# A change to a kernel

A Trainium2 kernel in Tile. Each change is traced through the code before it is run; then its result is given, and at the end why.

## The inputs

The reference program's inputs, by name, type and shape:

~~~text
x: float32 [12500, 128]
src: int32 [212500]
dst: int32 [212500]
edge_weight: float32 [212500]
L0_gnn_W1: float32 [128, 128]
L0_gnn_att_src1: float32 [4, 32]
L0_gnn_att_dst1: float32 [4, 32]
L0_gnn_bias1: float32 [128]
L0_gnn_W2: float32 [128, 128]
L0_gnn_att_src2: float32 [4, 32]
L0_gnn_att_dst2: float32 [4, 32]
L0_gnn_bias2: float32 [128]
L1_gnn_Wm: float32 [257, 128]
L1_gnn_bm: float32 [128]
L1_gnn_W1: float32 [256, 128]
L1_gnn_b1: float32 [128]
L1_gnn_W2: float32 [128, 128]
L1_gnn_b2: float32 [128]
~~~

## The kernel

This version passes the check below.

~~~python
from contextlib import ExitStack
import numpy as np
import concourse.bass as bass
import concourse.tile as tile
from concourse import mybir
from concourse._compat import with_exitstack
from concourse.bass import ds
F32 = mybir.dt.float32
I32 = mybir.dt.int32
BF = mybir.dt.bfloat16
AF = mybir.ActivationFunctionType
ALU = mybir.AluOpType
PSUM = bass.MemoryType.PSUM
DRAM = bass.MemoryType.DRAM
P = 128
N = 12500
E = 212500
H = 4
C = 32
T = 16
S = T * P
Q = 2024
NW = -(-E // Q)
NT = -(-N // P) + 1
NPAD = NT * P
FRONT = P
EPAD = FRONT + E + S + 2 * T
TAIL = 20000
BIG = 1.0e30
ROW = P + 2 * H
GROUPS = [1, 2, 4, 8, 15, 15, 15, 15, 15, 15]
@with_exitstack
def body(ctx, tc, xT, xpad, src, dst, ew, W1, W1T, att, bias1, W2, W2T, bias2, Wm, bm, Wu, b1, Wo, b2, out):
    nc = tc.nc
    assert sum(GROUPS) == NW
    cst = ctx.enter_context(tc.tile_pool(name="cst", bufs=1))
    res = ctx.enter_context(tc.tile_pool(name="res", bufs=1))
    gp = ctx.enter_context(tc.tile_pool(name="gp", bufs=4))
    b2p = ctx.enter_context(tc.tile_pool(name="b2p", bufs=2))
    b3p = ctx.enter_context(tc.tile_pool(name="b3p", bufs=3))
    dp = ctx.enter_context(tc.tile_pool(name="dp", bufs=1, space=DRAM))
    ps = ctx.enter_context(tc.tile_pool(name="ps", bufs=2, space=PSUM))
    ps1 = ctx.enter_context(tc.tile_pool(name="ps1", bufs=1, space=PSUM))
    tab1 = dp.tile([NPAD, ROW], F32, name="tab1")
    tab2 = dp.tile([NPAD, ROW], F32, name="tab2")
    ytab = dp.tile([NPAD, P], F32, name="ytab")
    zctab = dp.tile([NPAD, 2 * P], F32, name="zctab")
    iota1 = cst.tile([P, P], F32, name="iota1")
    nc.gpsimd.iota(iota1, pattern=[[1, P]], base=1, channel_multiplier=0,
                   allow_small_or_imprecise_dtypes=True)
    pcol = cst.tile([P, 1], F32, name="pcol")
    nc.gpsimd.iota(pcol, pattern=[[0, 1]], base=1, channel_multiplier=1,
                   allow_small_or_imprecise_dtypes=True)
    qcol = cst.tile([P, 1], F32, name="qcol")
    nc.gpsimd.iota(qcol, pattern=[[0, 1]], base=0, channel_multiplier=Q,
                   allow_small_or_imprecise_dtypes=True)
    ident = cst.tile([P, P], F32, name="ident")
    nc.vector.tensor_scalar(ident, iota1, pcol, None, op0=ALU.is_equal)
    iotab = cst.tile([P, P], BF, name="iotab")
    nc.vector.tensor_copy(iotab, iota1)
    identb = cst.tile([P, P], BF, name="identb")
    nc.vector.tensor_copy(identb, ident)
    ones = cst.tile([P, 1], F32, name="ones")
    nc.vector.memset(ones, 1.0)
    zrow = cst.tile([P, 2 * P], F32, name="zrow")
    nc.vector.memset(zrow, 0.0)
    for k in range(2):
        rows = slice(NPAD - (k + 1) * P, NPAD - k * P)
        nc.scalar.dma_start(tab2[rows, :], zrow[:, :ROW])
        nc.scalar.dma_start(ytab[rows, :], zrow[:, :P])
        nc.scalar.dma_start(zctab[rows, :], zrow)
    look = cst.tile([NW, P + 1], I32, name="look")
    nc.sync.dma_start(look, bass.AP(tensor=dst.tensor, offset=dst.offset + FRONT - P,
                                    ap=[[Q, NW], [1, P + 1]]))
    nz = cst.tile([NW, 1], F32, name="nz")
    nc.vector.tensor_scalar(nz, pcol[:NW], 1.0, None, op0=ALU.is_gt)
    nwf = cst.tile([NW, 1], F32, name="nwf")
    nc.vector.tensor_tensor(nwf, look[:, P:P + 1], nz, op=ALU.mult)
    same = cst.tile([NW, P], F32, name="same")
    nc.vector.tensor_tensor(same, look[:, :P], look[:, P:P + 1].to_broadcast([NW, P]), op=ALU.is_equal)
    delta = cst.tile([NW, 1], F32, name="delta")
    nc.vector.tensor_reduce(delta, same, axis=mybir.AxisListType.X, op=ALU.add)
    wreg = cst.tile([NW, 2], I32, name="wreg")
    nc.vector.tensor_copy(wreg[:, 0:1], nwf)
    nc.vector.tensor_tensor(wreg[:, 1:2], qcol[:NW], delta, op=ALU.subtract)
    nwm1 = cst.tile([NW, 1], F32, name="nwm1")
    nc.vector.tensor_scalar(nwm1, nwf, -1.0, None, op0=ALU.add)
    pnb = ps1.tile([P, 512], F32, name="pnb", tag="acc")
    nc.tensor.matmul(pnb[:, :NW], nwm1.to_broadcast([NW, P]), ident[:NW, :NW], start=True, stop=True)
    nbc = cst.tile([P, NW], F32, name="nbc")
    nc.vector.tensor_copy(nbc, pnb[:, :NW])
    def reg(w, i, lo, hi, after):
        if w == 0:
            return 0
        with ExitStack() as st:
            if after is not None:
                st.enter_context(tc.issue_after(after.ins))
            return nc.sync.value_load(wreg[w:w + 1, i:i + 1], min_val=lo, max_val=hi)
    stored = []
    fetched = []
    def node_reg(w):
        return reg(w, 0, 0, N - 1, stored[-2] if len(stored) > 1 else None)
    def base_reg(w):
        return reg(w, 1, w * Q - P, w * Q, fetched[-3] if len(fetched) > 2 else None)
    def wtile(name, ap, shape):
        t = cst.tile(shape, F32, name=name)
        nc.scalar.dma_start(t, ap)
        return t
    w1e = cst.tile([P, ROW], F32, name="w1e")
    nc.scalar.dma_start(w1e[:, :P], W1)
    w2e = cst.tile([P, ROW], F32, name="w2e")
    nc.scalar.dma_start(w2e[:, :P], W2)
    w1t = wtile("w1t", W1T, [P, P])
    w2t = wtile("w2t", W2T, [P, P])
    attc = wtile("attc", att.rearrange("k p -> p k"), [P, 4])
    bmask = cst.tile([P, H], F32, name="bmask")
    nc.vector.memset(bmask, 0.0)
    for h in range(H):
        nc.vector.memset(bmask[h * C:(h + 1) * C, h:h + 1], 1.0)
    for wt, we, k in ((w1t, w1e, 0), (w2t, w2e, 2)):
        amat = cst.tile([P, 2, H], F32, name=f"amat{k}")
        for i in range(2):
            nc.vector.tensor_scalar(amat[:, i, :], bmask, attc[:, k + i:k + i + 1], None, op0=ALU.mult)
        pa = ps1.tile([P, 512], F32, name="pa", tag="fin")
        nc.tensor.matmul(pa[:, :2 * H], wt, amat.rearrange("p a h -> p (a h)"), start=True, stop=True)
        nc.vector.tensor_copy(we[:, P:], pa[:, :2 * H])
    def brow(name, ap, n=P):
        t = cst.tile([P, n], F32, name=name)
        nc.scalar.dma_start(t, bass.AP(tensor=ap.tensor, offset=ap.offset, ap=[[0, P], [1, n]]))
        return t
    CH = 11
    KT = NT // CH
    for ci in range(CH):
        xc = b2p.tile([P, KT * P], F32, name="xc")
        nc.sync.dma_start(xc, xT[:, ci * KT * P:(ci + 1) * KT * P])
        st = b2p.tile([P, KT, ROW], F32, name="st")
        for g in range(0, KT, 3):
            m = min(3, KT - g)
            pt = ps.tile([P, 512], F32, name="pt", tag="rt")
            for k in range(m):
                nc.tensor.matmul(pt[:, k * ROW:(k + 1) * ROW], xc[:, (g + k) * P:(g + k + 1) * P], w1e,
                                 start=True, stop=True)
            if (g // 3) % 2 == 0:
                nc.scalar.activation(st[:, g:g + m, :].rearrange("p k r -> p (k r)"), pt[:, :m * ROW], AF.Copy)
            else:
                nc.vector.tensor_copy(st[:, g:g + m, :].rearrange("p k r -> p (k r)"), pt[:, :m * ROW])
        nc.sync.dma_start(tab1[ci * KT * P:(ci + 1) * KT * P, :].rearrange("(k p) r -> p k r", p=P), st)
    bias1b = brow("bias1b", bias1)
    bias2b = brow("bias2b", bias2)
    bmb = brow("bmb", bm)
    b2b = brow("b2b", b2)
    wwb = brow("wwb", Wm[2 * P:2 * P + 1, :])
    wsd = cst.tile([P, 2, P], F32, name="wsd")
    nc.scalar.dma_start(wsd[:, 0, :], Wm[P:2 * P, :])
    nc.scalar.dma_start(wsd[:, 1, :], Wm[0:P, :])
    wu = cst.tile([P, 2, P], F32, name="wu")
    nc.scalar.dma_start(wu, Wu.rearrange("(k p) f -> p k f", p=P))
    wo = wtile("wo", Wo, [P, P])
    b1c = wtile("b1c", b1.rearrange("(p o) -> p o", o=1), [P, 1])
    srcs = res.tile([P, NW, T], I32, name="srcs")
    ews = res.tile([P, NW, T], F32, name="ews")
    dl1 = res.tile([P, NW, T], F32, name="dl1")
    dle = res.tile([P, NW, T], F32, name="dle")
    neg = res.tile([P, NW, T], F32, name="neg")
    isend = res.tile([P, NW, T], F32, name="isend")
    leadn = res.tile([P, NW, T], F32, name="leadn")
    neg64 = res.tile([P, NW, H, T], F32, name="neg64")
    dlc = res.tile([P, NW], F32, name="dlc")
    def prep(w0, k):
        d18 = b2p.tile([P, max(GROUPS), T + 2], I32, name="d18")
        for i in range(k):
            r = base_reg(w0 + i)
            nc.sync.dma_start(srcs[:, w0 + i, :], bass.AP(
                tensor=src.tensor, offset=src.offset + FRONT + r, ap=[[T, P], [1, T]]))
            nc.sync.dma_start(d18[:, i, :], bass.AP(
                tensor=dst.tensor, offset=dst.offset + FRONT - 1 + r, ap=[[T, P], [1, T + 2]]))
            fetched.append(nc.sync.dma_start(ews[:, w0 + i, :], bass.AP(
                tensor=ew.tensor, offset=ew.offset + FRONT + r, ap=[[T, P], [1, T]])))
        d = d18[:, :k]
        cur, prv, nxt = d[:, :, 1:T + 1], d[:, :, 0:T], d[:, :, 2:T + 2]
        ws = slice(w0, w0 + k)
        shp = [P, k, T]
        nc.vector.tensor_tensor(dl1[:, ws], cur, nbc[:, ws, None].to_broadcast(shp), op=ALU.subtract)
        nc.vector.tensor_tensor(isend[:, ws], cur, nxt, op=ALU.not_equal)
        nc.vector.tensor_tensor(dle[:, ws], dl1[:, ws], isend[:, ws], op=ALU.mult)
        nc.vector.tensor_tensor(neg[:, ws], cur, prv, op=ALU.is_equal)
        nc.vector.tensor_scalar(neg[:, ws], neg[:, ws], -1.0, BIG, op0=ALU.add, op1=ALU.mult)
        nc.vector.memset(neg[:, ws, 0:1], -BIG)
        lead = b2p.tile([P, max(GROUPS), T], F32, name="lead")[:, :k]
        nc.vector.tensor_tensor(lead, cur, d[:, :, 0:1].to_broadcast(shp), op=ALU.is_equal)
        nc.vector.tensor_scalar(leadn[:, ws], lead, -1.0, BIG, op0=ALU.add, op1=ALU.mult)
        for h in range(H):
            nc.scalar.activation(neg64[:, ws, h, :], neg[:, ws], AF.Copy)
        u = b2p.tile([P, max(GROUPS)], F32, name="u")[:, :k]
        nc.vector.scalar_tensor_tensor(u, isend[:, ws, T - 1], -1.0, lead[:, :, T - 1],
                                       op0=ALU.add, op1=ALU.mult)
        nc.vector.scalar_tensor_tensor(u, u, 1.0, lead[:, :, 0], op0=ALU.add, op1=ALU.mult)
        nc.vector.tensor_tensor(dlc[:, ws], u, dl1[:, ws, 0], op=ALU.mult)
    csm = []
    csl = []
    for i in range(2):
        t = cst.tile([H, P + 1], F32, name=f"csm{i}")
        nc.vector.memset(t[:, 0:1], -BIG)
        csm.append(t)
        t = cst.tile([P, P + 1], F32, name=f"csl{i}")
        nc.vector.memset(t[:, 0:1], -BIG)
        csl.append(t)
    def gather(g, table, w, n):
        for t in range(T):
            nc.gpsimd.indirect_dma_start(
                out=g[:, t, :n], out_offset=None, in_=table,
                in_offset=bass.IndirectOffsetOnAxis(ap=srcs[:, w, t:t + 1], axis=0))
    def split(parts, x, shape):
        rest = b2p.tile(shape, F32, name="rest", tag=f"rest{shape[1]}")
        nc.vector.tensor_copy(parts[0], x)
        nc.vector.tensor_tensor(rest, x, parts[0], op=ALU.subtract)
        nc.vector.tensor_copy(parts[1], rest)
        nc.vector.tensor_tensor(parts[2], rest, parts[1], op=ALU.subtract)
    def onehot(name, labels, k, dtype=F32):
        r = b2p.tile([P, k, P], dtype, name=name, tag=name)
        nc.vector.tensor_tensor(r, iota1[:, None, :].to_broadcast([P, k, P]),
                                labels.to_broadcast([P, k, P]), op=ALU.is_equal)
        return r
    def rstd_of(var):
        lv = b2p.tile([P, 1], F32, name="lv")
        nc.vector.tensor_scalar(lv, var, 1e-5, None, op0=ALU.add)
        ln = b2p.tile([P, 1], F32, name="ln")
        nc.scalar.activation(ln, lv, AF.Ln)
        r0 = b2p.tile([P, 1], F32, name="r0")
        nc.scalar.activation(r0, ln, AF.Exp, scale=-0.5)
        a = b2p.tile([P, 1], F32, name="nr")
        nc.vector.tensor_tensor(a, r0, r0, op=ALU.mult)
        nc.vector.scalar_tensor_tensor(a, a, -0.5, lv, op0=ALU.mult, op1=ALU.mult)
        nc.vector.scalar_tensor_tensor(a, a, 1.5, r0, op0=ALU.add, op1=ALU.mult)
        return a
    def layernorm(o, r):
        st6 = b2p.tile([P, 6], F32, name="st6")
        nc.vector.bn_stats(st6, r)
        mv = b2p.tile([P, 2], F32, name="mv")
        nc.vector.bn_aggr(mv, st6)
        rs = rstd_of(mv[:, 1:2])
        nc.vector.tensor_scalar(o, r, mv[:, 0:1], rs, op0=ALU.subtract, op1=ALU.mult)
    def transposed(x, name, func=AF.Copy):
        pt = ps1.tile([P, 512], F32, name="p" + name, tag="fin")
        nc.tensor.transpose(pt[:, :P], x, ident)
        o = b2p.tile([P, P], F32, name=name)
        nc.scalar.activation(o, pt[:, :P], func)
        return o
    def gat(layer, w, table, biasb):
        g = gp.tile([P, T, ROW], F32, name="g")
        gather(g, table, w, ROW)
        nr = node_reg(w)
        hn = b3p.tile([P, ROW], F32, name="hn")
        nc.sync.dma_start(hn, table[ds(nr, P), :])
        rb = onehot("rb", dl1[:, w, :, None], T, BF)
        rt = b2p.tile([P, T, P], BF, name="rt")
        for q in range(0, T, 8):
            pt = ps.tile([P, 8, P], BF, name="ptr", tag="rt")
            for t in range(8):
                nc.tensor.transpose(pt[:, t, :], rb[:, q + t, :], identb)
            nc.scalar.activation(rt[:, q:q + 8, :].rearrange("p t e -> p (t e)"),
                                 pt.rearrange("p t e -> p (t e)"), AF.Copy)
        r = b2p.tile([P, T, P], F32, name="r")
        nc.scalar.activation(r.rearrange("p t e -> p (t e)"), rb.rearrange("p t e -> p (t e)"), AF.Copy)
        ad3 = b2p.tile([P, 3, H], BF, name="ad3")
        split([ad3[:, k, :] for k in range(3)], hn[:, P + H:P + 2 * H], [P, H])
        z0 = b2p.tile([P, H], F32, name="z0")
        nc.vector.tensor_tensor(z0, hn[:, P:P + H], hn[:, P + H:P + 2 * H], op=ALU.add)
        es = b2p.tile([P, H], F32, name="es")
        nc.vector.scalar_tensor_tensor(es, z0, 0.2, z0, op0=ALU.mult, op1=ALU.max)
        p1 = ps.tile([P, T, 3 * H], F32, name="p1", tag="pe")
        for t in range(T):
            nc.tensor.matmul(p1[:, t, :], rt[:, t, :], ad3.rearrange("p k h -> p (k h)"), start=True, stop=True)
        z = b2p.tile([P, H, T], F32, name="z")
        nc.vector.tensor_reduce(z.rearrange("p h t -> p t h"), p1.rearrange("p t (k h) -> p t h k", k=3),
                                axis=mybir.AxisListType.X, op=ALU.add)
        nc.vector.tensor_tensor(z, z, g[:, :, P:P + H].rearrange("p t h -> p h t"), op=ALU.add)
        e = b2p.tile([P, H, T], F32, name="e")
        zf, ef = z.rearrange("p h t -> p (h t)"), e.rearrange("p h t -> p (h t)")
        nc.vector.scalar_tensor_tensor(ef, zf, 0.2, zf, op0=ALU.mult, op1=ALU.max)
        f = b2p.tile([P, H, T], F32, name="f")
        nc.vector.tensor_tensor_scan(f.rearrange("p h t -> p (h t)"),
                                     neg64[:, w].rearrange("p h t -> p (h t)"), ef, -BIG,
                                     op0=ALU.add, op1=ALU.max)
        sm = ps.tile([P, 4, P], F32, name="sm", tag="sm")
        nc.tensor.transpose(sm[:H, 0, :], leadn[:, w, T - 1:T].to_broadcast([P, H]), ident)
        pas = b2p.tile([H, P], F32, name="pas")
        nc.scalar.activation(pas, sm[:H, 0, :], AF.Copy)
        nc.tensor.transpose(sm[:H, 1, :], f[:, :, T - 1], ident)
        cs = csm[w % 2]
        nc.vector.tensor_tensor_scan(cs[:, 1:], pas, sm[:H, 1, :], -BIG, op0=ALU.add, op1=ALU.max)
        nc.tensor.transpose(sm[:, 2, :H], cs[:, :P], ident[:H, :H])
        t1 = b2p.tile([P, H, T], F32, name="t1")
        nc.vector.tensor_tensor(t1, sm[:, 2, :H, None].to_broadcast([P, H, T]),
                                leadn[:, w, None, :].to_broadcast([P, H, T]), op=ALU.add)
        nc.vector.tensor_tensor(t1, t1, f, op=ALU.max)
        nc.vector.tensor_tensor(t1, t1, isend[:, w, None, :].to_broadcast([P, H, T]), op=ALU.mult)
        fe = b2p.tile([P, T, 3 * H + 1], BF, name="fe")
        split([fe[:, :, k * H:(k + 1) * H].rearrange("p t h -> p h t") for k in range(3)], t1, [P, H, T])
        nc.scalar.activation(fe[:, :, 3 * H], isend[:, w], AF.Copy)
        for t in range(T):
            nc.tensor.matmul(sm[:, 3, :3 * H + 1], rb[:, t, :], fe[:, t, :], start=(t == 0), stop=(t == T - 1),
                             skip_group_check=True)
        hb = b2p.tile([P, 1], F32, name="hb")
        nc.vector.tensor_scalar(hb, sm[:, 3, 3 * H:3 * H + 1], -1.0, BIG, op0=ALU.add, op1=ALU.mult)
        mx = b2p.tile([P, H], F32, name="mx")
        nc.vector.tensor_reduce(mx, sm[:, 3, :3 * H].rearrange("p (k h) -> p h k", k=3),
                                axis=mybir.AxisListType.X, op=ALU.add)
        nc.vector.scalar_tensor_tensor(mx, mx, hb, es, op0=ALU.add, op1=ALU.max)
        mx3 = b2p.tile([P, 3, H], BF, name="mx3")
        split([mx3[:, k, :] for k in range(3)], mx, [P, H])
        p2 = ps.tile([P, T, 3 * H], F32, name="p2", tag="pe")
        for t in range(T):
            nc.tensor.matmul(p2[:, t, :], rt[:, t, :], mx3.rearrange("p k h -> p (k h)"), start=True, stop=True)
        p2v = b2p.tile([P, H, T], F32, name="p2v")
        nc.vector.tensor_reduce(p2v.rearrange("p h t -> p t h"), p2.rearrange("p t (k h) -> p t h k", k=3),
                                axis=mybir.AxisListType.X, op=ALU.add)
        d = b2p.tile([P, H, T], F32, name="d")
        nc.vector.tensor_tensor(d, e, p2v, op=ALU.min)
        nc.vector.tensor_tensor(d, d, p2v, op=ALU.subtract)
        nc.scalar.activation(g[:, :, P:P + H], d.rearrange("p h t -> p t h"), AF.Exp)
        gh = g[:, :, :P].rearrange("p t (h c) -> p t h c", h=H)
        nc.vector.tensor_tensor(gh, gh, g[:, :, P:P + H, None].to_broadcast([P, T, H, C]), op=ALU.mult)
        acc = ps1.tile([P, 512], F32, name="acc", tag="acc")
        for t in range(T):
            nc.tensor.matmul(acc[:, :P + H], r[:, t, :], g[:, t, :P + H], start=(t == 0), stop=(t == T - 1))
        wself = b2p.tile([P, H], F32, name="wself")
        nc.vector.tensor_tensor(wself, es, mx, op=ALU.subtract)
        nc.scalar.activation(wself, wself, AF.Exp)
        den = b2p.tile([P, H], F32, name="den")
        nc.vector.scalar_tensor_tensor(den, acc[:, P:P + H], 1e-16, wself, op0=ALU.add, op1=ALU.add)
        nc.vector.reciprocal(den, den)
        o = b2p.tile([P, P], F32, name="o")
        oh = o.rearrange("p (h c) -> p h c", h=H)
        nc.vector.tensor_tensor(oh, hn[:, :P].rearrange("p (h c) -> p h c", h=H),
                                wself[:, :, None].to_broadcast([P, H, C]), op=ALU.mult)
        nc.vector.tensor_tensor(o, acc[:, :P], o, op=ALU.add)
        nc.vector.tensor_tensor(oh, oh, den[:, :, None].to_broadcast([P, H, C]), op=ALU.mult)
        nc.vector.tensor_tensor(o, o, biasb, op=ALU.add)
        pf = None
        if layer == 1:
            ot = transposed(o, "ot", AF.Relu)
            pf = ps1.tile([P, 512], F32, name="pf", tag="fin")
            nc.tensor.matmul(pf[:, :ROW], ot, w2e, start=True, stop=True)
            row = b2p.tile([P, ROW], F32, name="row")
            nc.scalar.activation(row, pf[:, :ROW], AF.Copy)
            stored.append(nc.sync.dma_start(tab2[ds(nr, P), :], row))
        else:
            xn = b2p.tile([P, P], F32, name="xn")
            nc.sync.dma_start(xn, xpad[ds(nr, P), :])
            nc.vector.scalar_tensor_tensor(o, o, 0.0, xn, op0=ALU.max, op1=ALU.add)
            zc = b2p.tile([P, 2, P], F32, name="zc")
            layernorm(zc[:, 0, :], o)
            zt = transposed(zc[:, 0, :], "zt")
            pf = ps1.tile([P, 512], F32, name="pf", tag="fin")
            nc.tensor.matmul(pf[:, :2 * P], zt, wsd.rearrange("p k f -> p (k f)"), start=True, stop=True)
            yr = b2p.tile([P, P], F32, name="yr")
            nc.scalar.activation(yr, pf[:, :P], AF.Copy)
            nc.vector.tensor_tensor(zc[:, 1, :], pf[:, P:2 * P], bmb, op=ALU.add)
            nc.sync.dma_start(ytab[ds(nr, P), :], yr)
            stored.append(nc.sync.dma_start(zctab[ds(nr, P), :], zc.rearrange("p k f -> p (k f)")))
    def sage(w):
        g = gp.tile([P, T, ROW], F32, name="g")
        gather(g, ytab, w, P)
        nr = node_reg(w)
        nc.vector.memset(g[:, :, P:P + 1], 1.0)
        zc = b3p.tile([P, 2, P], F32, name="zcl")
        nc.sync.dma_start(zc.rearrange("p k f -> p (k f)"), zctab[ds(nr, P), :])
        re = onehot("r", dle[:, w, :, None], T)
        rc = onehot("rc", dlc[:, w:w + 1, None], 1)
        pm = ps.tile([P, 4, P], F32, name="pm", tag="rt")
        nc.tensor.matmul(pm[:, 0, :], leadn[:, w, T - 1:T].to_broadcast([P, P]), ident, start=True, stop=True)
        pas = b2p.tile([P, P], F32, name="pasl")
        nc.scalar.activation(pas, pm[:, 0, :], AF.Copy)
        zt = transposed(zc[:, 0, :], "ztl")
        for t in range(T):
            nc.vector.scalar_tensor_tensor(g[:, t, :P], wwb, ews[:, w, t:t + 1], g[:, t, :P],
                                           op0=ALU.mult, op1=ALU.add)
            if t:
                nc.vector.scalar_tensor_tensor(g[:, t, :P], g[:, t - 1, :P], neg[:, w, t:t + 1], g[:, t, :P],
                                               op0=ALU.add, op1=ALU.max)
        acc = ps1.tile([P, 512], F32, name="acc", tag="acc")
        for t in range(T):
            nc.tensor.matmul(acc[:, :P + 1], re[:, t, :], g[:, t, :P + 1], start=(t == 0), stop=(t == T - 1))
        pc = ps.tile([P, 4, P], F32, name="pc", tag="sm")
        nc.tensor.transpose(pc[:, 0, :], g[:, T - 1, :P], ident)
        cs = csl[w % 2]
        nc.vector.tensor_tensor_scan(cs[:, 1:], pas, pc[:, 0, :], -BIG, op0=ALU.add, op1=ALU.max)
        nc.tensor.transpose(pc[:, 1, :], cs[:, :P], ident)
        ci = b2p.tile([P, P], F32, name="ci")
        nc.scalar.activation(ci, pc[:, 1, :], AF.Copy)
        nc.tensor.matmul(pc[:, 2, :], rc[:, 0, :], ci, start=True, stop=True)
        pk = ps.tile([P, T, 3 * H], F32, name="pk", tag="pe")
        pkf = pk.rearrange("p t h -> p (t h)")
        nc.tensor.matmul(pkf[:, 0:1], rc[:, 0, :], ones, start=True, stop=True)
        hb = b2p.tile([P, 2], F32, name="hbl")
        nc.vector.tensor_scalar(hb[:, 0:1], pkf[:, 0:1], -1.0, BIG, op0=ALU.add, op1=ALU.mult)
        nc.vector.tensor_copy(hb[:, 1:2], acc[:, P:P + 1])
        a = b2p.tile([P, P], F32, name="a")
        nc.scalar.activation(a, acc[:, :P], AF.Copy)
        nc.vector.scalar_tensor_tensor(a, pc[:, 2, :], hb[:, 0:1], a, op0=ALU.add, op1=ALU.max)
        nc.vector.scalar_tensor_tensor(a, zc[:, 1, :], hb[:, 1:2], a, op0=ALU.mult, op1=ALU.add)
        at = transposed(a, "at")
        ph = ps1.tile([P, 512], F32, name="ph", tag="fin")
        nc.tensor.matmul(ph[:, :P], wu[:, 0, :], zt, start=True, stop=False)
        nc.tensor.matmul(ph[:, :P], wu[:, 1, :], at, start=False, stop=True)
        ht = b2p.tile([P, P], F32, name="ht")
        nc.scalar.activation(ht, ph[:, :P], AF.Relu, bias=b1c)
        po = ps1.tile([P, 512], F32, name="po", tag="fin")
        nc.tensor.matmul(po[:, :P], ht, wo, start=True, stop=True)
        rr = b2p.tile([P, P], F32, name="rr")
        nc.vector.tensor_tensor(rr, po[:, :P], b2b, op=ALU.add)
        nc.vector.tensor_tensor(rr, rr, zc[:, 0, :], op=ALU.add)
        layernorm(rr, rr)
        stored.append(nc.sync.dma_start(out[ds(nr, P), :], rr))
    w0 = 0
    starts = []
    for k in GROUPS:
        starts.append((w0, k))
        w0 += k
    prep(*starts[0])
    prep(*starts[1])
    for gi, (w0, k) in enumerate(starts):
        if gi + 2 < len(starts):
            prep(*starts[gi + 2])
        for w in range(w0, w0 + k):
            gat(1, w, tab1, bias1b)
    for w in range(NW):
        gat(2, w, tab2, bias2b)
    for w in range(NW):
        sage(w)
def kernel(x, src, dst, edge_weight, L0_gnn_W1, L0_gnn_att_src1, L0_gnn_att_dst1, L0_gnn_bias1, L0_gnn_W2,
           L0_gnn_att_src2, L0_gnn_att_dst2, L0_gnn_bias2, L1_gnn_Wm, L1_gnn_bm, L1_gnn_W1, L1_gnn_b1,
           L1_gnn_W2, L1_gnn_b2):
    import concourse.bacc as bacc
    from concourse.bass_utils import run_bass_kernel_spmd
    x, src, dst, edge_weight = (np.asarray(a) for a in (x, src, dst, edge_weight))
    def padded(a, fill_front, fill_tail):
        f = np.full((FRONT,), fill_front, a.dtype)
        t = np.full((EPAD - FRONT - E,), fill_tail, a.dtype)
        return np.concatenate([f, a, t])
    xp = np.concatenate([x, np.zeros((NPAD - N, P), x.dtype)])
    arrays = {
        "xT": np.ascontiguousarray(xp.T),
        "xpad": xp,
        "src": padded(src, 0, 0),
        "dst": padded(dst, -1, TAIL),
        "ew": padded(edge_weight, 0, 0),
        "W1": np.asarray(L0_gnn_W1),
        "W1T": np.ascontiguousarray(np.asarray(L0_gnn_W1).T),
        "att": np.stack([np.asarray(a).reshape(P) for a in
                         (L0_gnn_att_src1, L0_gnn_att_dst1, L0_gnn_att_src2, L0_gnn_att_dst2)]),
        "bias1": np.asarray(L0_gnn_bias1),
        "W2": np.asarray(L0_gnn_W2),
        "W2T": np.ascontiguousarray(np.asarray(L0_gnn_W2).T),
        "bias2": np.asarray(L0_gnn_bias2),
        "Wm": np.asarray(L1_gnn_Wm),
        "bm": np.asarray(L1_gnn_bm),
        "Wu": np.asarray(L1_gnn_W1),
        "b1": np.asarray(L1_gnn_b1),
        "Wo": np.asarray(L1_gnn_W2),
        "b2": np.asarray(L1_gnn_b2),
    }
    nc = bacc.Bacc("TRN2", target_bir_lowering=False, num_devices=1)
    feed, args = {}, {}
    for name, a in arrays.items():
        feed[f"in_{name}_dram"] = a
        args[name] = nc.dram_tensor(f"in_{name}_dram", a.shape, mybir.dt.from_np(a.dtype),
                                    kind="ExternalInput").ap()
    args["out"] = nc.dram_tensor("out_dram", (NPAD, P), F32, kind="ExternalOutput").ap()
    with tile.TileContext(nc) as tc:
        body(tc, **args)
    r = run_bass_kernel_spmd(nc, [feed], core_ids=[0])
    return r.results[0]["out_dram"][:N]
~~~

## The check

Each version is built for the chip and then run in the instruction-level simulator with its race detector on. The run must end, and the outputs must be finite and agree with the reference within bounds. A version can fail by a data race, a semaphore race, a deadlock, NaN or inf, wrong values, a read of memory that it has not written, or a refusal by the build. The simulator fills memory that was never written with NaN and refuses most reads of bytes that still belong to an earlier tile. Tile gives a tile its slot at its first write; tiles of one tag take their slots in the order in which the code first writes them, while other ready work may be reordered; a deadlock over slots is found when the kernel is built.

## Change 1, to the kernel above

~~~diff
--- before.py
+++ after.py
@@ -37,7 +37,7 @@
     res = ctx.enter_context(tc.tile_pool(name="res", bufs=1))
     gp = ctx.enter_context(tc.tile_pool(name="gp", bufs=4))
     b2p = ctx.enter_context(tc.tile_pool(name="b2p", bufs=2))
-    b3p = ctx.enter_context(tc.tile_pool(name="b3p", bufs=3))
+    b3p = ctx.enter_context(tc.tile_pool(name="b3p", bufs=4))
     dp = ctx.enter_context(tc.tile_pool(name="dp", bufs=1, space=DRAM))
     ps = ctx.enter_context(tc.tile_pool(name="ps", bufs=2, space=PSUM))
     ps1 = ctx.enter_context(tc.tile_pool(name="ps1", bufs=1, space=PSUM))
@@ -222,17 +222,18 @@
                                 labels.to_broadcast([P, k, P]), op=ALU.is_equal)
         return r
     def rstd_of(var):
-        lv = b2p.tile([P, 1], F32, name="lv")
-        nc.vector.tensor_scalar(lv, var, 1e-5, None, op0=ALU.add)
-        ln = b2p.tile([P, 1], F32, name="ln")
-        nc.scalar.activation(ln, lv, AF.Ln)
-        r0 = b2p.tile([P, 1], F32, name="r0")
-        nc.scalar.activation(r0, ln, AF.Exp, scale=-0.5)
+        v = b2p.tile([P, 1], F32, name="v")
+        nc.vector.tensor_scalar(v, var, 1e-5, None, op0=ALU.add)
+        y = b2p.tile([P, 1], F32, name="y")
+        yi = y.bitcast(I32)
+        nc.vector.tensor_scalar(yi, v.bitcast(I32), 1, None, op0=ALU.logical_shift_right)
+        nc.vector.tensor_scalar(yi, yi, -1.0, float(0x5F3759DF), op0=ALU.mult, op1=ALU.add)
         a = b2p.tile([P, 1], F32, name="nr")
-        nc.vector.tensor_tensor(a, r0, r0, op=ALU.mult)
-        nc.vector.scalar_tensor_tensor(a, a, -0.5, lv, op0=ALU.mult, op1=ALU.mult)
-        nc.vector.scalar_tensor_tensor(a, a, 1.5, r0, op0=ALU.add, op1=ALU.mult)
-        return a
+        for _ in range(3):
+            nc.vector.scalar_tensor_tensor(a, y, y, v, op0=ALU.mult, op1=ALU.mult)
+            nc.vector.tensor_scalar(a, a, -0.5, 1.5, op0=ALU.mult, op1=ALU.add)
+            nc.vector.tensor_tensor(y, y, a, op=ALU.mult)
+        return y
     def layernorm(o, r):
         st6 = b2p.tile([P, 6], F32, name="st6")
         nc.vector.bn_stats(st6, r)
@@ -246,12 +247,30 @@
         o = b2p.tile([P, P], F32, name=name)
         nc.scalar.activation(o, pt[:, :P], func)
         return o
-    def gat(layer, w, table, biasb):
-        g = gp.tile([P, T, ROW], F32, name="g")
-        gather(g, table, w, ROW)
+    def run(fetch, stages, before=lambda w: None):
+        got, live = [], []
+        for i in range(NW + 4):
+            if i < NW:
+                got.append(fetch(i))
+            if 2 <= i < NW + 2:
+                before(i - 2)
+                live.append(stages(i - 2, got[i - 2]))
+            for gen in list(live):
+                if next(gen, live) is live:
+                    live.remove(gen)
+    def own(layer, w, table):
         nr = node_reg(w)
         hn = b3p.tile([P, ROW], F32, name="hn")
         nc.sync.dma_start(hn, table[ds(nr, P), :])
+        xn = None
+        if layer == 2:
+            xn = b3p.tile([P, P], F32, name="xn")
+            nc.sync.dma_start(xn, xpad[ds(nr, P), :])
+        return nr, hn, xn
+    def gat(layer, w, table, biasb, mine):
+        nr, hn, xn = mine
+        g = gp.tile([P, T, ROW], F32, name="g")
+        gather(g, table, w, ROW)
         rb = onehot("rb", dl1[:, w, :, None], T, BF)
         rt = b2p.tile([P, T, P], BF, name="rt")
         for q in range(0, T, 8):
@@ -271,6 +290,7 @@
         p1 = ps.tile([P, T, 3 * H], F32, name="p1", tag="pe")
         for t in range(T):
             nc.tensor.matmul(p1[:, t, :], rt[:, t, :], ad3.rearrange("p k h -> p (k h)"), start=True, stop=True)
+        yield
         z = b2p.tile([P, H, T], F32, name="z")
         nc.vector.tensor_reduce(z.rearrange("p h t -> p t h"), p1.rearrange("p t (k h) -> p t h k", k=3),
                                 axis=mybir.AxisListType.X, op=ALU.add)
@@ -324,6 +344,7 @@
         acc = ps1.tile([P, 512], F32, name="acc", tag="acc")
         for t in range(T):
             nc.tensor.matmul(acc[:, :P + H], r[:, t, :], g[:, t, :P + H], start=(t == 0), stop=(t == T - 1))
+        yield
         wself = b2p.tile([P, H], F32, name="wself")
         nc.vector.tensor_tensor(wself, es, mx, op=ALU.subtract)
         nc.scalar.activation(wself, wself, AF.Exp)
@@ -346,8 +367,6 @@
             nc.scalar.activation(row, pf[:, :ROW], AF.Copy)
             stored.append(nc.sync.dma_start(tab2[ds(nr, P), :], row))
         else:
-            xn = b2p.tile([P, P], F32, name="xn")
-            nc.sync.dma_start(xn, xpad[ds(nr, P), :])
             nc.vector.scalar_tensor_tensor(o, o, 0.0, xn, op0=ALU.max, op1=ALU.add)
             zc = b2p.tile([P, 2, P], F32, name="zc")
             layernorm(zc[:, 0, :], o)
@@ -359,13 +378,16 @@
             nc.vector.tensor_tensor(zc[:, 1, :], pf[:, P:2 * P], bmb, op=ALU.add)
             nc.sync.dma_start(ytab[ds(nr, P), :], yr)
             stored.append(nc.sync.dma_start(zctab[ds(nr, P), :], zc.rearrange("p k f -> p (k f)")))
-    def sage(w):
+    def own_z(w):
+        nr = node_reg(w)
+        zc = b3p.tile([P, 2, P], F32, name="zcl")
+        nc.sync.dma_start(zc.rearrange("p k f -> p (k f)"), zctab[ds(nr, P), :])
+        return nr, zc
+    def sage(w, mine):
+        nr, zc = mine
         g = gp.tile([P, T, ROW], F32, name="g")
         gather(g, ytab, w, P)
-        nr = node_reg(w)
         nc.vector.memset(g[:, :, P:P + 1], 1.0)
-        zc = b3p.tile([P, 2, P], F32, name="zcl")
-        nc.sync.dma_start(zc.rearrange("p k f -> p (k f)"), zctab[ds(nr, P), :])
         re = onehot("r", dle[:, w, :, None], T)
         rc = onehot("rc", dlc[:, w:w + 1, None], 1)
         pm = ps.tile([P, 4, P], F32, name="pm", tag="rt")
@@ -373,6 +395,7 @@
         pas = b2p.tile([P, P], F32, name="pasl")
         nc.scalar.activation(pas, pm[:, 0, :], AF.Copy)
         zt = transposed(zc[:, 0, :], "ztl")
+        yield
         for t in range(T):
             nc.vector.scalar_tensor_tensor(g[:, t, :P], wwb, ews[:, w, t:t + 1], g[:, t, :P],
                                            op0=ALU.mult, op1=ALU.add)
@@ -393,6 +416,7 @@
         pk = ps.tile([P, T, 3 * H], F32, name="pk", tag="pe")
         pkf = pk.rearrange("p t h -> p (t h)")
         nc.tensor.matmul(pkf[:, 0:1], rc[:, 0, :], ones, start=True, stop=True)
+        yield
         hb = b2p.tile([P, 2], F32, name="hbl")
         nc.vector.tensor_scalar(hb[:, 0:1], pkf[:, 0:1], -1.0, BIG, op0=ALU.add, op1=ALU.mult)
         nc.vector.tensor_copy(hb[:, 1:2], acc[:, P:P + 1])
@@ -420,15 +444,13 @@
         w0 += k
     prep(*starts[0])
     prep(*starts[1])
-    for gi, (w0, k) in enumerate(starts):
-        if gi + 2 < len(starts):
-            prep(*starts[gi + 2])
-        for w in range(w0, w0 + k):
-            gat(1, w, tab1, bias1b)
-    for w in range(NW):
-        gat(2, w, tab2, bias2b)
-    for w in range(NW):
-        sage(w)
+    first = {w0: gi for gi, (w0, _) in enumerate(starts)}
+    def more(w):
+        if w in first and first[w] + 2 < len(starts):
+            prep(*starts[first[w] + 2])
+    run(lambda w: own(1, w, tab1), lambda w, mine: gat(1, w, tab1, bias1b, mine), more)
+    run(lambda w: own(2, w, tab2), lambda w, mine: gat(2, w, tab2, bias2b, mine))
+    run(own_z, sage)
 def kernel(x, src, dst, edge_weight, L0_gnn_W1, L0_gnn_att_src1, L0_gnn_att_dst1, L0_gnn_bias1, L0_gnn_W2,
            L0_gnn_att_src2, L0_gnn_att_dst2, L0_gnn_bias2, L1_gnn_Wm, L1_gnn_bm, L1_gnn_W1, L1_gnn_b1,
            L1_gnn_W2, L1_gnn_b2):
~~~

### Trace

1. The diff, hunk by hunk.
 - `b3p` goes from 3 to 4 buffers (tags `hn`, `zcl`, and now `xn`).
 - `rstd_of` drops Ln/Exp on ScalarE for a shift, an integer-style subtraction and three Newton steps on VectorE (tags `v`, `y`, `nr`).
 - `run` drives generators; `own` takes the `node_reg`, `hn` and `xn` loads out of `gat`.
 - `gat` gets a `yield` after `p1` and one after `acc`; the old `xn` load goes.
 - `own_z` takes `zcl` out of `sage`, which gets two yields.
 - The final loops become three `run` calls, with `prep` called through `more`.

2. Does `run` start and finish every window? NW = ceil(212500/2024) = 105, and `GROUPS` sums to 105. The loop has i = 0..108.
 - Trips 0 and 1 only fetch. Trip 2 fetches 2 and runs seg1(0). Trip 3 runs seg2(0), seg1(1). Trip 4 fetches 4, then seg3(0), seg2(1), seg1(2).
 - Trip 50: fetch 50, seg3(46), seg2(47), seg1(48).
 - Generator 104 is appended at i = 106; seg2 runs at 107, seg3 at 108. The third `next` returns the default `live`, and `live.remove(gen)` acts while a copy is iterated.
 - All 105 complete, in window order.

3. Does `prep` still precede its readers? `before(i - 2)` runs before the generator exists, and the body including `gather` starts at the later `next`. Groups 0 and 1 (windows 0 to 2) are prepared up front; `more(0)` prepares the group at w = 3, `more(1)` the one at w = 7. `own` reads nothing that `prep` writes. Every `srcs` row is written before its gather.

4. Slots of `hn`, the tightest place. In trip i, `own` first-writes hn(i), while seg3(i-4), later in the same trip, still reads `hn[:, :P]`. The code order thus has five live tiles (i-4..i) for four slots. Is that a cycle?
 - hn(4) needs the slot of hn(0), released after the multiply by `wself` in seg3(0).
 - seg3(0) needs acc(0), es(0), mx(0), hn(0), none of which depends on hn(4). hn(4) is first consumed by seg1(4) at trip 6.
 - The load is held back while ready work goes ahead, and hn(5) follows it. The same relation holds at i = 50 and i = 104.
 - `xn` has the same life, last read by `o, o, 0.0, xn`; `zcl` is last read by `rr, rr, zc[:, 0, :]`, also in seg3. The late load costs overlap, with no wait in the other direction.

5. Do the sync-queue order edges make that a cycle? At fetch(i) `stored` covers windows up to i-5, so `stored[-2]` is store(i-6). For i = 6 that is store(0). The edge puts value_load(6) behind store(0), which needs only window 0. All edges point backwards, including across layers. Up to six node registers may be live on SP, against two before, plus about three base registers. The register file's size is not in the printed lines, and the Trainium skill does not say; some risk remains.

6. Two-slot `b2p` tags across yields. In one trip the order is seg3(w-2), seg2(w-1), seg1(w).
 - `rb`, `rt`, `r`: written in seg1, last read in seg2. seg1(w) takes the slot of w-2, finished a trip ago.
 - `es`: read last in seg3(w-2), emitted before es(w) is written. `mx(w-1)` replaces mx(w-3), also finished.
 - sage: `pasl`, `rc`, `re` end in seg2; `ztl` ends in seg3, before seg1(w) writes the next. `g` has four slots and ends in seg2.
 None needs a third slot.

7. PSUM. `rt`, `pe`, `sm` twice plus `acc`, `fin` once gives eight banks, unchanged.
 - `pe` order: p1(w-1), p2(w-1), p1(w), p2(w). p1(w) takes the slot of p1(w-1), read by `z` earlier in the trip.
 - `acc`, one slot: seg3(w-2) reads it before seg2(w-1) starts its matmuls.
 - sage: `pc` and `pk` live from seg2 to seg3; the next seg2 takes the other slot. `fin` tiles are each evacuated within one segment before the next.
 - The skill's PSUM page says that a `first_mm` matmul clears a whole bank's written-bits per quadrant; the accumulating `acc` and `ph` each own a bank throughout, and `sm[:, 3]`'s chain is not split by a yield. That holds.

8. `rstd_of` in numbers. For v = 1.0 the bits are 0x3F800000; shifted right by 1, 0x1FC00000 = 532676608. Then 0x5F3759DF - that is about 0x3F7759DF, y ≈ 0.966. By the skill, shifts act on raw bits while arithmetic passes through fp32, exact only below 2^24. Rounding here costs tens of units in a 2^23 mantissa, about 1e-5. Newton takes the error 3.4e-2 → 1.7e-3 → 5e-6 → rounding level. The formula `y*y*v`, times -0.5 plus 1.5, times y is right. v ≥ 1e-5, so nothing overflows.

9. Are the operands legal and written? `v` is written as fp32 then read through `v.bitcast(I32)`; `yi` writes all of `y` before any fp32 read. All are SBUF [P, 1] from partition 0; the pointer scalar `y` is fp32. The shift has integer input, output and immediate, and does not mix with an arithmetic op in one instruction. Whether a tile accepts `bitcast` lies in the builder; an ordinary view.

10. Space in bytes per partition, padded to 32.
 - `cst`: 13888. `res`: 7·6720 + 26880 + 448 = 74368. `gp`: 4·8704 = 34816.
 - `b2p` without `xn`: 38880 per buffer, 77760.
 - `b3p`: 4·(544 + 1024 + 512) = 8320.
 - Sum 209152, against about 208 KiB. It fits with about 3,700 spare.

11. DRAM order. `own(2, ...)` and `own_z` are traced after the previous `run` ended, so the reads of `tab2` and `zctab` follow every store in program order and Tile tracks them. Stores to overlapping rows stay in window order because seg3 runs in window order, so the later window still overwrites the earlier one's incomplete rows. `xpad[ds(nr, P)]` reaches at most row 12627 of 12672.

12. Weighing. No certain fault was met. The riskiest new access is hn(i)'s load into the slot of hn(i-4) before that tile's last reader in code order; it closes because the reader, `nc.vector.tensor_tensor(oh, hn[:, :P]...`, needs nothing from window i. Leftover risks are a slot deadlock in the build, register pressure on SP, and space. The forecast is a pass.

Verdict before the run: it passes the check (chance of passing: 85 in 100).

### Result

The version passed the check.

## Why change 1 passed

A near version deadlocked:

~~~text
DeadlockException: Deadlock detected!
Tile zcl_52014 (needed by I-52015, InstDMACopy from kernel.py::384) is waiting for a slot of tag 'zcl' (without tag= or offset=, a tile's tag is its name) of pool 'b3p' (bufs=4); all of that tag's slots are held by zcl_51789, zcl_51800, zcl_51811, zcl_51884.
Tile ztl_52076 (needed by I-52077, InstActivation from kernel.py::248) is waiting for a slot of tag 'ztl' (without tag= or offset=, a tile's tag is its name) of pool 'b2p' (bufs=2); all of that tag's slots are held by ztl_51873, ztl_51946.
[cut]
~~~

From that version to this one:

~~~diff
--- before.py
+++ after.py
@@ -256,5 +256,5 @@
                 before(i - 2)
                 live.append(stages(i - 2, got[i - 2]))
-            for gen in live[::-1]:
+            for gen in list(live):
                 if next(gen, live) is live:
                     live.remove(gen)
~~~

The forward walk `for gen in list(live):` keeps it right. Each trip emits the third part of window w-2, then the second of w-1, then the first of w. `ztl` has two slots and is read last by the `wu[:, 0, :], zt` matmul in the third part, so ztl(w-2) is freed before ztl(w) is written.

The near version walked `live[::-1]`. Its first part of w wrote ztl(w) while two held both slots; the message shows ztl_52076 waiting on ztl_51873 and ztl_51946, windows 2, 0 and 1 if the sage windows are counted in order. ztl(w) is filled from a transpose in the single `fin` buffer, first written before `transposed(a, "at")` of w-2. That later `fin` tile likely waits for the transpose's release, the copy waits for ztl(w-2), and ztl(w-2) waits for the matmul into `ph`, also `fin`, behind it. The message is cut before any `fin` tile, so that link is inferred.

The `zcl` wait, four slots held, is likely a consequence: the passing order also asks for a fifth `zcl` before the oldest is released, but that oldest reader there needs nothing from the new window.

The rule, first writes of one tag keep code order, comes from the check's text; the slot counts come from the code and message.

On a chip. No chip run of this version is shown, and a pass in the simulator leaves that open.

The trace in hindsight. The forecast was right. Step 6 decided it: `ztl` "ends in seg3, before seg1(w) writes the next", which is the order the near version reversed; step 7 adds that each `fin` tile is evacuated before the next. Step 4 closes the fifth `hn` and `zcl`.

Step 11 is false in one number: "reaches at most row 12627". The start is at most 12499, so the last row of 128 is 12626; 12627 is the exclusive end, still inside 12672. The byte sums in step 10 recount to 209152.

Step 5's register count and step 9's `bitcast` rested on the builder. The pass settles both for the build and simulator, along with space and slots.

To carry over. When a loop is cut into generator stages sharing small tile pools, list per trip the order in which stages are emitted, and check that the stage releasing a tag's oldest slot comes before the stage first-writing its next tile or, where it comes later as for `hn` and `zcl` here, that it needs nothing from the new window, directly or through another tag's slot, especially where a single-buffered tag is used by both.
